# A change to a kernel

A Trainium2 kernel in raw Bass. Each change is traced through the code before it is run; then its result is given, and at the end why.

## The inputs

From the reference program:

~~~python
kernel_name = 'mk_flamingo_gated_d2_seqx_r8_0ed603'
~~~

The reference program's inputs, by name, type and shape:

~~~text
x: float32 [32, 64, 128]
ctx_1024: float32 [32, 64, 128]
mask_Bx1xS2_ik1: int32 [32, 1, 64]
g_xattn: float32 [2]
g_ffn: float32 [2]
L0_ffn_U1: float32 [128, 32]
L0_ffn_V1: float32 [32, 512]
L0_ffn_b1: float32 [512]
L0_ffn_U2: float32 [512, 32]
L0_ffn_V2: float32 [32, 128]
L0_ffn_b2: float32 [128]
L1_xattn_Wq: float32 [128, 128]
L1_xattn_bq: float32 [128]
L1_xattn_Wk: float32 [128, 128]
L1_xattn_bk: float32 [128]
L1_xattn_Wv: float32 [128, 128]
L1_xattn_bv: float32 [128]
L1_xattn_Wo: float32 [128, 128]
L1_xattn_bo: float32 [128]
L1_ffn_in_proj_w: float32 [384, 128]
L1_ffn_in_proj_b: float32 [384]
L1_ffn_out_proj_w: float32 [128, 128]
L1_ffn_out_proj_b: float32 [128]
L1_ffn_ln1_g: float32 [128]
L1_ffn_ln1_b: float32 [128]
L1_ffn_ln2_g: float32 [128]
L1_ffn_ln2_b: float32 [128]
L1_ffn_wg: float32 [128, 8]
L1_ffn_w1: float32 [8, 128, 512]
L1_ffn_b1: float32 [8, 512]
L1_ffn_w2: float32 [8, 512, 128]
L1_ffn_b2: float32 [8, 128]
~~~

## The kernel

This version passes the check below. Parts that the changes do not touch are left out, as marked.

~~~python
from contextlib import ExitStack
import concourse.bass as bass
from concourse import mybir
F32 = mybir.dt.float32
BF16 = mybir.dt.bfloat16
I32 = mybir.dt.int32
I16 = mybir.dt.int16
ALU = mybir.AluOpType
ACT = mybir.ActivationFunctionType
AX_X = mybir.AxisListType.X
P = 128
D = 128
NB, NS = 32, 64
T = NB * NS // P
G = 4
# ... lines 16 to 19 left out
FC = 4
# ... lines 21 to 24 left out
E = 8
CAP = NB * NS // E
# ... lines 27 to 32 left out
A, B, C, SA, LN1, LN2 = range(6)
BQ, BK, BV, IPB, L1G, L1B, FB1, MB1 = 0, 1, 2, 3, 6, 7, 8, 12
NROWS = MB1 + E * FC
(J_CTX0, J_CTX1, J_W, J_CTX2, J_COL, J_KT0, J_VT0, J_CTX3, J_U2, J_U1, J_KT1, J_VT1, J_F1, J_F2,
 J_KT2, J_VT2, J_KT3, J_VT3, J_IP) = range(19)
J_CTX = (J_CTX0, J_CTX1, J_CTX2, J_CTX3)
J_KT = (J_KT0, J_KT1, J_KT2, J_KT3)
J_VT = (J_VT0, J_VT1, J_VT2, J_VT3)
J_W1 = J_IP + 1
J_WC = J_W1 + E
W1_ORDER = [4, 5, 6, 7, 0, 1, 2, 3]
RING = (6, 7, 0, 1, 2, 3)
PAIRS = [(2 * (k // E) + odd, k % E) for step in range(2 * E + E // 2) for odd, k in ((0, step), (1, step - E // 2))
         if 0 <= k < 2 * E]
LAST = [max(i for i, (g, _) in enumerate(PAIRS) if g == group) for group in range(G)]
def opened_by(i):
    return sum(e == 0 for _, e in PAIRS[:i + 1])
# ... lines 50 to 57 stand in the diff
def program(nc, x, ctxt, mask, g_xattn, g_ffn, U1, V1, b1, U2, V2, b2,
            Wq, bq, Wk, bk, Wv, bv, Wo, bo,
            ipw, ipb, opw, opb, ln1g, ln1b, ln2g, ln2b, wg, w1, mb1, w2, mb2, out):
    with ExitStack() as ctx:
        def sb(name, shape, dt=F32):
            return ctx.enter_context(nc.sbuf_tensor(name, shape, dt))
        def sem(name):
            return ctx.enter_context(nc.semaphore(name))
        def row(v):
            return v.rearrange("(o n) -> o n", o=1)
        def spread(ap, k):
            return ap.unsqueeze(1).to_broadcast([P, k, ap.shape[1]])
# ... lines 70 to 93 left out
        vo = sb("vo", [P, T, D])
# ... lines 95 to 103 left out
        v1 = sb("v1", [R, FC * P])
        u2 = sb("u2", [P, FC, R])
# ... lines 106 to 112 left out
        wgs = sb("wgs", [P, E])
        w1s = sb("w1s", [P, E, FC * P])
        w2s = sb("w2s", [P, E, FC, D])
        w1T = sb("w1T", [P, E, FC, P])
# ... lines 117 to 120 left out
        wc = sb("wc", [P, E, D])
        b1z = sb("b1z", [P, FC, E * (E + 1)])
        mb2s = sb("mb2s", [E, D])
        c8 = sb("c8", [E, D])
# ... lines 125 to 131 left out
        hT = sb("hT", [P, FC, T * P])
# ... lines 133 to 145 left out
        lsh, lexp, oh, ranked = (prob[:, 2 * i:2 * i + 2, :].rearrange("p a (b e) -> p (a b) e", e=E)
# ... lines 147 to 150 left out
        rank8 = sb("rank8", [P, E])
        best = sb("best", [P, T])
        chosen = sb("chosen", [P, T, E], BF16)
        kept = sb("kept", [P, T, E], BF16)
        kept0 = sb("kept0", [P, T])
        keptT = kmT[0:E, :]
# ... lines 157 to 162 left out
        ld_x = [sem(f"ld_x{g}") for g in range(G)]
        ld_ctx = [sem(f"ld_ctx{g}") for g in range(G)]
        ld_mask, ld_w, ld_rows, ld_gate, ld_bo = (sem(n) for n in ("ld_mask", "ld_w", "ld_rows", "ld_gate", "ld_bo"))
        ld_ffn, ld_b2, ld_ip, ld_bc, ld_moe = (sem(n) for n in ("ld_ffn", "ld_b2", "ld_ip", "ld_bc", "ld_moe"))
        ld_w1, ld_w2 = sem("ld_w1"), sem("ld_w2")
        stored = sem("stored")
        pool_own = sem("pool_own")
        ident_ready, moe_const = sem("ident_ready"), sem("moe_const")
        prep_filled, prep_taken, k_masked, v_masked, vo_ready, c8_ready, c8_filled = (
            sem(n) for n in ("prep_filled", "prep_taken", "k_masked", "v_masked", "vo_ready", "c8_ready", "c8_filled"))
        gates_ready, bo_ready = sem("gates_ready"), sem("bo_ready")
        mbias_ready = sem("mbias_ready")
        dve_own = sem("dve_own")
        stats_ready, rstd_ready, norm_ready = (
            [sem(f"{n}{s}") for s in range(6)] for n in ("stats_ready", "rstd_ready", "norm_ready"))
        xT_filled, xT_ready = ([sem(f"{n}{s}") for s in range(4)] for n in ("xT_filled", "xT_ready"))
        vo_filled = sem("vo_filled")
        score_filled, negmax_ready, prob_a, prob_c, shifted, exped = (
            sem(n) for n in ("score_filled", "negmax_ready", "prob_a", "prob_c", "shifted", "exped"))
        probT_filled, probT_ready, pv_filled, x1_ready, x3_ready = (
            sem(n) for n in ("probT_filled", "probT_ready", "pv_filled", "x1_ready", "x3_ready"))
        h_filled, h_ready, ffn_filled, xb2_ready = (
            sem(n) for n in ("h_filled", "h_ready", "ffn_filled", "xb2_ready"))
        qc_filled, qc_ready = sem("qc_filled"), sem("qc_ready")
        qd_filled, qd_ready, kd_filled, kd_ready, vd_filled, vd_ready = (
            sem(n) for n in ("qd_filled", "qd_ready", "kd_filled", "kd_ready", "vd_filled", "vd_ready"))
        sd_filled, sd_shifted, sd_exped, pdT_ready, od_filled, od_ready, op_filled, xr_ready = (
            sem(n) for n in ("sd_filled", "sd_shifted", "sd_exped", "pdT_ready", "od_filled", "od_ready",
                             "op_filled", "xr_ready"))
        hatT_filled, y1T_ready, y1_ready, lg_filled, lsh_ready, lexp_ready, chosen_ready, count_filled = (
            sem(n) for n in ("hatT_filled", "y1T_ready", "y1_ready", "lg_filled", "lsh_ready", "lexp_ready",
                             "chosen_ready", "count_filled"))
        b1z_cleared = sem("b1z_cleared")
        last_hat_ready = sem("last_hat_ready")
        kept_ready, keptT_filled, keptT_ready, gate_ready, kept0_ready = (
            sem(n) for n in ("kept_ready", "keptT_filled", "keptT_ready", "gate_ready", "kept0_ready"))
        expert_filled, opened, selected, bias_filled, gb_ready, y1b_ready, xf_ready, res_ready = (
            sem(n) for n in ("expert_filled", "opened", "selected", "bias_filled", "gb_ready", "y1b_ready", "xf_ready",
                             "res_ready"))
        def tiles(g):
            return range(g * TG, (g + 1) * TG)
        def grp(g):
            return slice(g * TG, (g + 1) * TG)
        def key_cols(batch):
            c = (batch // 8 * TG + batch % 4) * P + batch % 8 // 4 * KEYS
            return slice(c, c + KEYS)
        def slot(t):
            return t // TG * TG + t % 2 * 2 + t % TG // 2
        block = ctx.enter_context(nc.Block())
        @block.sync
        def _(sp):
# ... lines 214 to 216 left out
            for g in range(G):
                sp.dma_start(x0[:, grp(g), :], xv[:, grp(g), :]).then_inc(ld_x[g], 16)
                for h in range(2):
                    sp.dma_start(ctxv[h * KEYS:(h + 1) * KEYS, grp(g), :], cv[g, h, :, :, :]).then_inc(ld_ctx[g], 16)
                if g == 0:
                    sp.dma_start(mrow[:, :], mask.rearrange("b o s -> o (b s)")).then_inc(ld_mask, 16)
            for i, w in enumerate((Wk, Wv, Wq, Wo)):
                sp.dma_start(w_rows[:, i, :], w).then_inc(ld_w, 16)
            for i, v in ((BQ, bq), (BK, bk), (BV, bv), (L1G, ln1g), (L1B, ln1b)):
                sp.dma_start(rows[i:i + 1, :], row(v)).then_inc(ld_rows, 16)
            sp.dma_start(rows[IPB:IPB + 3, :], ipb.rearrange("(i n) -> i n", n=D)).then_inc(ld_rows, 16)
            sp.dma_start(rows[FB1:FB1 + FC, :], b1.rearrange("(i n) -> i n", n=P)).then_inc(ld_rows, 16)
            sp.dma_start(rows[MB1:MB1 + E * FC, :], mb1.rearrange("e (c n) -> (e c) n", n=P)).then_inc(ld_rows, 16)
            sp.dma_start(gates_in[:, 0:2], row(g_xattn).to_broadcast([P, 2])).then_inc(ld_gate, 16)
            sp.dma_start(gates_in[:, 2:4], row(g_ffn).to_broadcast([P, 2])).then_inc(ld_gate, 16)
            sp.dma_start(u1[:, :], U1).then_inc(ld_ffn, 16)
            sp.dma_start(v1[:, :], V1).then_inc(ld_ffn, 16)
            sp.dma_start(u2[:, :, :], U2.rearrange("(c f) r -> f c r", f=P)).then_inc(ld_ffn, 16)
            sp.dma_start(v2[:, :], V2).then_inc(ld_ffn, 16)
            sp.dma_start(b2g[:, :], row(b2).to_broadcast([P, D])).then_inc(ld_b2, 16)
            sp.dma_start(bo16[:, :], row(bo).to_broadcast([P, D])).then_inc(ld_bo, 16)
            sp.dma_start(ip_rows[:, 0:3, :], ipw.rearrange("(i e) d -> e i d", i=3)).then_inc(ld_ip, 16)
            sp.dma_start(ip_rows[:, 3, :], opw).then_inc(ld_ip, 16)
            sp.dma_start(w1s[:, :, :], w1.rearrange("e d f -> d e f")).then_inc(ld_w1, 16)
            sp.dma_start(w2s[:, :, :, :], w2.rearrange("e (c f) d -> f e c d", f=P)).then_inc(ld_w2, 16)
            for dst, v in ((vbb, ipb[2 * D:3 * D]), (obb, opb), (l1gb, ln1g), (l1bb, ln1b), (l2gb, ln2g), (l2bb, ln2b)):
                sp.dma_start(dst[:, :], row(v).to_broadcast([P, D])).then_inc(ld_bc, 16)
            sp.dma_start(wgs[:, :], wg).then_inc(ld_moe, 16)
            sp.dma_start(mb2s[:, :], mb2).then_inc(ld_moe, 16)
            for g in range(G):
                sp.wait_ge(res_ready, g + 1)
                sp.dma_start(ov[:, grp(g), :], res[:, grp(g), :]).then_inc(stored, 16)
            sp.wait_ge(stored, 16 * G)
        (S_XA, S_SCORE_A, S_PT_A, S_PV_A, S_XB, S_HIDDEN, S_OUT_B, S_XC, S_Q, S_SCORE_C, S_PT_C, S_PV_C, S_XD,
         S_QK) = range(14)
        STEPS = G + S_QK
        def has(g):
            return 0 <= g < G
        @block.gpsimd
        def _(pool):
            own = [0]
            def after(ins):
                own[0] += 1
                ins.then_inc(pool_own, 1)
                pool.wait_ge(pool_own, own[0])
            nc.gpsimd.memset(minus_half[:, :], -0.5)
# ... lines 263 to 266 left out
            def rsqrt(s, g):
                pool.wait_ge(stats_ready[s], g + 1)
                nc.gpsimd.tensor_tensor(rstd[:, grp(g)], veps[:, grp(g)], minus_half[:, :],
                                        ALU.pow).then_inc(rstd_ready[s], 1)
# ... lines 271 to 275 left out
            def mask_heads(buf, jobs, g):
                pool.wait_ge(prep_taken, jobs[g] + 1)
# ... lines 278 to 280 left out
            def add_b2(g):
                pool.wait_ge(x1_ready, g + 1)
                nc.gpsimd.tensor_tensor(xb2[:, grp(g), :], x1[:, grp(g), :], spread(b2g[:, :], TG),
                                        ALU.add).then_inc(xb2_ready, 1)
            def final_base(g):
                pool.wait_ge(x3_ready, g + 1)
# ... lines 287 to 292 left out
            for g in range(G):
                rsqrt(A, g)
# ... lines 295 to 302 left out
            for s in range(STEPS):
                if has(s - S_PV_C):
                    rsqrt(SA, s - S_PV_C)
                if has(s - S_OUT_B):
                    rsqrt(C, s - S_OUT_B)
                if has(s - S_PV_A):
                    rsqrt(B, s - S_PV_A)
# ... lines 310 to 317 left out
                if has(s - S_HIDDEN):
                    mask_heads(kmT, J_KT, s - S_HIDDEN)
                if s == S_XC + 2:
# ... lines 321 to 323 left out
                if has(s - S_PV_C):
                    final_base(s - S_PV_C)
                if has(s - S_XD):
                    self_base(s - S_XD)
# ... lines 328 to 330 left out
            nc.gpsimd.iota(rank8[:, :], pattern=[[-1, E]], base=E, channel_multiplier=0,
                           allow_small_or_imprecise_dtypes=True).then_inc(moe_const, 1)
            for g in range(G):
                rsqrt_shift(LN1, g)
            for g in range(G):
                if g < G - 1:
                    pool.wait_ge(norm_ready[LN1], g + 1)
                else:
                    pool.wait_ge(last_hat_ready, 1)
                after(nc.gpsimd.tensor_tensor(y1[:, grp(g), :], hat[:, grp(g), :], spread(l1gb[:, :], TG), ALU.mult))
                nc.gpsimd.tensor_tensor(y1[:, grp(g), :], y1[:, grp(g), :], spread(l1bb[:, :], TG),
                                        ALU.add).then_inc(y1_ready, 1)
            pool.wait_ge(moe_const, 4)
            for g in range(G):
                pool.wait_ge(gb_ready, g + 1)
# ... lines 346 to 357 stand in the diff
        def _(act):
            def take(j, dst, src, **kw):
                act.wait_ge(prep_filled, j + 1)
                fn = ACT.Identity if kw else ACT.Copy
                nc.scalar.activation(dst, src, fn, **kw).then_inc(prep_taken, 1)
            def job(j):
                return ps[:, job_bank(j), :]
            def take_w1(i):
                take(J_W1 + i, w1T[:, W1_ORDER[i], :, :], job(J_W1 + i).rearrange("p (c n) -> p c n", c=FC))
            def take_wc(i):
                e = W1_ORDER[2 * i]
                take(J_WC + i, wc[:, e:e + 2, :], job(J_WC + i)[:, 0:2 * D].rearrange("p (e n) -> p e n", e=2))
# ... lines 370 to 390 left out
            def gelu(g, c):
                act.wait_ge(h_filled, g * FC + c + 1)
                nc.scalar.activation(hT[:, c, g * GT:(g + 1) * GT], ps[:, 4 + c % 2, :], ACT.Gelu_apprx_tanh,
                                     bias=col[:, FB1 + c:FB1 + c + 1], scale=1.0).then_inc(h_ready, 1)
            def exp_a(g):
                act.wait_ge(negmax_ready, g + 1)
                for i in range(TG):
                    q = g * TG + i
                    ins = nc.scalar.activation(prob[:, q, :], ps[:, g, i * KEYS:(i + 1) * KEYS], ACT.Exp,
                                               bias=negmax[:, q:q + 1], scale=SCALE_A, accum_out=ssum[:, q, 0:1])
                ins.then_inc(prob_a, 1)
# ... lines 402 to 407 left out
                nc.scalar.activation(dst[:, :, 8 * g:8 * g + 8], ps[:, bank, :].rearrange("p (n l) -> p n l", n=N),
                                     ACT.Identity, bias=col[:, IPB + which:IPB + which + 1], scale=1.0).then_inc(done, 1)
            def take_heads(g):
                act.wait_ge(od_filled, g + 1)
                for k in range(4):
                    ins = nc.scalar.activation(
                        oT[:, :, 16 * g:16 * g + 16].rearrange("p l (q k) -> p k q l", k=4)[:, k],
                        ps[:, 4 + k, 0:P].rearrange("p (q l) -> p q l", q=TG), ACT.Copy)
                ins.then_inc(od_ready, 1)
            def take_hatT(g):
                act.wait_ge(hatT_filled, g + 1)
# ... lines 419 to 424 stand in the diff
                if has(s - S_XD):
                    take_xT_by_n(s - S_XD)
                if has(s - S_PT_C):
                    take_probT(1, s - S_PT_C)
                if has(s - S_Q):
                    g = s - S_Q
                    act.wait_ge(qc_filled, g + 1)
                    nc.scalar.activation(qcT[:, g * GT:(g + 1) * GT], ps[:, g, :], ACT.Identity,
# ... lines 433 to 438 stand in the diff
                    for c in range(FC):
                        gelu(s - S_HIDDEN, c)
                if has(s - S_XB):
                    take_xT(B, s - S_XB)
                if has(s - S_PT_A):
                    take_probT(0, s - S_PT_A)
# ... lines 445 to 451 stand in the diff
                if s == 2:
                    act.wait_ge(prep_filled, J_COL + 1)
                    act.wait_ge(b1z_cleared, 1)
                    nc.scalar.activation(b1z[:, :, :].rearrange("p c (e k) -> p e c k", k=E + 1)[:, :, :, 0],
                                         job(J_COL)[:, MB1:MB1 + E * FC].rearrange("p (e c) -> p e c", c=FC), ACT.Copy)
                    take(J_COL, col[:, :], job(J_COL)[:, 0:NROWS])
                    act.wait_ge(ld_gate, 32)
                    nc.scalar.activation(gates[:, :], gates_in[:, :], ACT.Tanh).then_inc(gates_ready, 1)
                    act.wait_ge(prep_taken, J_COL + 1)
                    take_kt(0)
                    take_vt(0)
                if s == 3:
                    take(J_U2, u2T, job(J_U2)[0:R, :])
                    take(J_U1, u1T, job(J_U1)[0:R, 0:P])
                    take_kt(1)
                    take_vt(1)
                if s == 4:
                    take(J_F1, f1, job(J_F1))
                    take(J_F2, f2, job(J_F2).rearrange("p (c n) -> p c n", c=FC))
# ... lines 471 to 492 stand in the diff
            normalise(LN1, 2, xr, hat)
            for g in range(1, G):
                take_hatT(g)
            act.wait_ge(lsh_ready, 1)
            nc.scalar.activation(lexp[:, :, :], lsh[:, :, :], ACT.Exp).then_inc(lexp_ready, 1)
            def open_sum(g):
                act.wait_ge(expert_filled, PAIRS.index((g, 0)) + 1)
                act.wait_ge(kept0_ready, 1)
                for t in tiles(g):
                    ins = nc.scalar.activation(acc[:, t, :], ps[:, RING[PAIRS.index((g, 0)) % len(RING)],
                                                                t % TG * P:(t % TG + 1) * P], ACT.Copy,
                                               scale=kept0[:, t:t + 1])
                ins.then_inc(opened, 1)
            for g in range(G):
                if g == 0:
                    open_sum(0)
# ... lines 509 to 522 stand in the diff
        @block.tensor
        def _(pe):
            def mm(o, lhsT, rhs, start=True, stop=True):
                return nc.tensor.matmul(o, lhsT, rhs, start=start, stop=stop)
            def job(j):
                if job_before(j):
                    pe.wait_ge(prep_taken, job_before(j))
                return ps[:, job_bank(j), :]
            def transpose4(dst, src):
                for i in range(4):
                    ins = nc.tensor.transpose(dst[:, i * P:(i + 1) * P], src(i), ident[:, :])
                return ins
# ... lines 535 to 544 left out
            def prob_values(k, g, values):
                pe.wait_ge(probT_ready, k * G + g + 1)
                for t in tiles(g):
                    i, half = t % 2, t % TG // 2
                    for b in range(2):
                        j = g * TG + (2 * (t % TG) + b) % TG
                        ins = mm(ps[64 * b:64 * b + 64, 6 if half else g, i * P:(i + 1) * P],
                                 probT[64 * half:64 * half + 64, g, i, 64 * b:64 * b + 64],
                                 values[64 * half:64 * half + 64, j, :])
                ins.then_inc(pv_filled, 1)
            def w1_job(i):
                transpose4(job(J_W1 + i), lambda c: w1s[:, W1_ORDER[i], c * P:(c + 1) * P]).then_inc(prep_filled, 1)
            def wc_job(j):
                o = job(J_WC + j)
                pe.wait_ge(ld_w2, 16)
                pe.wait_ge(prep_taken, J_W1 + 2 * (j + 1))
                for i in range(2):
                    e = W1_ORDER[2 * j + i]
                    for c in range(FC):
                        ins = mm(o[:, i * P:(i + 1) * P], w1T[:, e, c, :], w2s[:, e, c, :],
                                 start=(c == 0), stop=(c == FC - 1))
                ins.then_inc(prep_filled, 1)
# ... lines 567 to 588 left out
                        ins = mm(ps[64 * b:64 * b + 64, g, c:c + KEYS],
                                 qcT[:, t * P + 64 * b:t * P + 64 * b + 64], kmT[:, key_cols(2 * t + b)])
                ins.then_inc(score_filled, 1)
            def values_out(g):
                pe.wait_ge(v_masked, g + 1)
                if g == 0:
                    pe.wait_ge(prep_taken, J_IP)
                else:
                    pe.wait_ge(vo_ready, g)
                for i in range(TG):
                    c = (g * TG + i) * P
                    ins = mm(ps[:, 7, i * P:(i + 1) * P], vmT[:, c:c + P], wT[:, 3, :])
# ... lines 601 to 607 stand in the diff
            def ffn_out(g):
                pe.wait_ge(h_ready, (g + 1) * FC)
                for i in range(TG):
                    t = g * TG + i
                    for c in range(FC):
                        ins = mm(ps[:, g, i * P:(i + 1) * P], hT[:, c, t * P:(t + 1) * P], f2[:, c, :],
                                 start=(c == 0), stop=(c == FC - 1))
# ... lines 615 to 620 stand in the diff
                    mm(ps[:, g, :], ipT[:, 0, :], xnl[:, :, 8 * g:8 * g + 8]).then_inc(qd_filled, 1)
                    if g == 0:
                        pe.wait_ge(vo_ready, G)
# ... lines 624 to 637 stand in the diff
                    scores_c(s - S_SCORE_C)
                if has(s - S_Q):
# ... lines 640 to 645 stand in the diff
                    ffn_out(s - S_OUT_B)
                if has(s - S_HIDDEN):
                    g = s - S_HIDDEN
                    pe.wait_ge(xT_ready[B], g + 1)
                    for c in range(FC):
                        hidden(g, c)
                    values_out(g)
                if has(s - S_XB):
                    x_transposes(B, s - S_XB)
                if has(s - S_PV_A):
                    g = s - S_PV_A
                    if g > 0:
                        pe.wait_ge(x1_ready, g)
                    prob_values(0, g, ctxv)
                if has(s - S_PT_A):
                    prob_transposes(0, s - S_PT_A)
                if has(s - S_SCORE_A):
                    scores_a(s - S_SCORE_A)
# ... lines 664 to 670 left out
                if s == 2:
                    pe.wait_ge(ld_rows, 16 * 8)
                    nc.tensor.transpose(job(J_COL)[:, 0:NROWS], rows[:, :], ident[0:NROWS, 0:NROWS]).then_inc(prep_filled, 1)
                    pe.wait_ge(prep_taken, J_W + 1)
                    kt_job(0)
                    vt_job(0)
                if s == 3:
                    pe.wait_ge(ld_ffn, 16 * 4)
                    o = job(J_U2)
                    for c in range(FC):
# ... lines 681 to 685 left out
                if s == 4:
                    o = job(J_F1)
                    pe.wait_ge(prep_taken, J_U1 + 1)
                    mm(o, u1T, v1[:, :]).then_inc(prep_filled, 1)
                    o = job(J_F2)
                    for c in range(FC):
                        ins = mm(o[:, c * P:(c + 1) * P], u2T[:, c * P:(c + 1) * P], v2[:, :])
                    ins.then_inc(prep_filled, 1)
                    pe.wait_ge(prep_taken, J_CTX3 + 1)
                    for g in (2, 3):
                        kt_job(g)
                        vt_job(g)
                if s == S_HIDDEN + G:
                    pe.wait_ge(h_ready, G * FC)
# ... lines 700 to 721 stand in the diff
                    pe.wait_ge(sd_shifted, g)
                for i in range(TG):
                    for k in range(4):
                        n = 4 * (g * TG + i) + k
                        for h in range(H1):
                            hs = slice(HD1 * h, HD1 * h + HD1)
                            ins = mm(ps[L * k:L * k + L, h, i * L:(i + 1) * L], qdT[hs, n, :], kdT[hs, n, :])
                ins.then_inc(sd_filled, 1)
            def head_values(g):
                pe.wait_ge(pdT_ready, g + 1)
                if g == 0:
                    pe.wait_ge(vd_ready, G)
                else:
                    pe.wait_ge(od_ready, g)
                for i in range(TG):
                    for h in range(H1):
                        for k in range(4):
                            ks = slice(L * k, L * k + L)
                            ins = mm(ps[HD1 * h:HD1 * h + HD1, 4 + k, i * L:(i + 1) * L],
                                     vd[ks, g * TG + i, HD1 * h:HD1 * h + HD1],
# ... lines 742 to 759 stand in the diff
                ins.then_inc(op_filled, 1)
            pe.wait_ge(ld_moe, 16 * 2)
            pe.wait_ge(ld_w2, 16)
            def expert(i):
                g, e = PAIRS[i]
                pe.wait_ge(y1T_ready, G if i == 5 else g + 1)
                before = i - len(RING)
                if before >= 0 and PAIRS[before][1] == 0:
                    pe.wait_ge(opened, opened_by(before))
                elif before >= 0:
                    pe.wait_ge(selected, selected_by(before))
                for t in range(TG):
                    c = g * GT + t * P
                    ins = mm(ps[:, RING[i % len(RING)], t * P:(t + 1) * P], y1T[:, c:c + P], wc[:, e, :])
                ins.then_inc(expert_filled, 1)
            def logits(g):
                pe.wait_ge(y1T_ready, g + 1)
                for t in tiles(g):
                    ins = mm(ps[:, 4, t * E:(t + 1) * E], y1T[:, t * P:(t + 1) * P], wgs[:, :])
                return ins
            def c8_terms(first, last):
                for i in range(first, last):
                    e, c = divmod(i, FC)
                    ins = mm(ps[0:E, 5, 0:P], b1z[:, c, e * E:(e + 1) * E], w2s[:, e, c, :],
                             start=(i == 0), stop=(i == E * FC - 1))
# ... lines 785 to 801 stand in the diff
            mm(ps[:, 4, T * E:2 * T * E], tri[:, :], chosen[:, :, :].rearrange("p t e -> p (t e)"), stop=False)
            for t in range(T - 1):
                ins = mm(ps[:, 4, (T + t + 1) * E:2 * T * E], ones[:, :], spread(chosen[:, t, :], T - 1 - t),
                         start=False, stop=(t == T - 2))
            ins.then_inc(count_filled, 1)
            for i in range(2, G * E):
                expert(i)
                g, part = divmod(i - 5, 3)
                if has(g) and part == 0:
                    pe.wait_ge(kept_ready, 1)
                    if g == 0:
                        pe.wait_ge(c8_ready, 1)
                    else:
                        pe.wait_ge(keptT_ready, g)
                    for t in range(TG):
                        ins = mm(ps[0:E, 5, t * P:(t + 1) * P], kept[:, g * TG + t, :], identb[:, :])
# ... lines 818 to 827 left out
        def _(dve):
# ... lines 829 to 875 left out
            def residual_a(g):
# ... lines 877 to 883 left out
                ins.then_inc(x1_ready, 1)
                dve.wait_ge(x1_ready, g + 1)
                statistics(B, g, x1)
            def take_vo(g):
                dve.wait_ge(vo_filled, g + 1)
                dve.wait_ge(bo_ready, 1)
                nc.vector.tensor_tensor(vo[:, grp(g), :], ps[:, 7, :].rearrange("p (t n) -> p t n", n=D),
                                        spread(bo16[:, :], TG), ALU.add).then_inc(vo_ready, 1)
# ... lines 892 to 918 left out
            def residual_c(g):
# ... lines 920 to 924 left out
                ins.then_inc(x3_ready, 1)
                dve.wait_ge(x3_ready, g + 1)
# ... lines 927 to 929 left out
            dve.wait_ge(ld_mask, 16)
            mask_bias(0)
            normalise(A, 0, x0, xn)
            for s in range(STEPS):
                if has(s - S_PV_C):
                    residual_c(s - S_PV_C)
                if has(s - S_SCORE_C):
                    shift_scores(s - S_SCORE_C)
                if has(s - S_PV_C):
                    normalise(SA, s - S_PV_C, x3, xn)
                if has(s - S_SCORE_C):
# ... lines 941 to 948 stand in the diff
                if has(s + 1):
                    dve.wait_ge(ld_x[s + 1], 16)
                    statistics(A, s + 1, x0)
                    mask_bias(s + 1)
                if has(s - S_SCORE_A):
                    row_maxima(s - S_SCORE_A)
                if has(s - S_PV_A):
                    normalise(B, s - S_PV_A, x1, xn)
# ... lines 957 to 963 stand in the diff
            def shift_heads(g):
                dve.wait_ge(sd_filled, g + 1)
                s = ps[:, 0:H1, 0:P].rearrange("p h (i m) -> p h i m", m=L)
                mark(nc.vector.tensor_reduce(mxd[:, :].rearrange("p (h i) -> p h i", h=H1), s, axis=AX_X, op=ALU.max))
                settle()
                if g >= 2:
                    dve.wait_ge(pdT_ready, g - 1)
                nc.vector.tensor_tensor(pd[:, g % 2, :, :].rearrange("p h (i m) -> p h i m", m=L), s,
                                        along(mxd[:, :].rearrange("p (h i) -> p h i", h=H1), L),
                                        ALU.subtract).then_inc(sd_shifted, 1)
            def weigh_heads(g):
                dve.wait_ge(sd_exped, g + 1)
                v = pd[:, g % 2, :, :].rearrange("p h (i m) -> p (h i) m", m=L)
                mark(nc.vector.tensor_reduce(sumd[:, g, :], v, axis=AX_X, op=ALU.add))
                settle()
                mark(nc.vector.reciprocal(rsd[:, g, :], sumd[:, g, :]))
                settle()
                mark(nc.vector.tensor_tensor(v, v, along(rsd[:, g, :], L), ALU.mult))
                settle()
                if g >= 2:
# ... lines 984 to 990 stand in the diff
            weigh_heads(G - 1)
            for g in range(G):
                dve.wait_ge(op_filled, g + 1)
                dve.wait_ge(xr_ready, g + 1)
                mark(nc.vector.tensor_tensor(xr[:, grp(g), :], ps[:, g, :].rearrange("p (t n) -> p t n", n=D),
                                             xr[:, grp(g), :], ALU.add))
                settle()
                statistics(LN1, g, xr)
            normalise(LN1, G - 1, xr, hat, last_hat_ready)
            dve.wait_ge(c8_filled, 1)
            dve.wait_ge(ld_moe, 16 * 2)
            nc.vector.tensor_tensor(c8[:, :], ps[0:E, 5, 0:P], mb2s[:, :], ALU.add).then_inc(c8_ready, 1)
            dve.wait_ge(lg_filled, 1)
            l8 = ps[:, 4, 0:T * E].rearrange("p (t e) -> p t e", e=E)
            mark(nc.vector.tensor_reduce(lmax[:, :], l8, axis=AX_X, op=ALU.max))
            settle()
            nc.vector.tensor_tensor(lsh[:, :, :], l8, along(lmax[:, :], E), ALU.subtract).then_inc(lsh_ready, 1)
# ... lines 1008 to 1014 left out
            nc.vector.tensor_tensor(chosen[:, :, :], ranked[:, :, :], along(best[:, :], E),
# ... lines 1016 to 1022 left out
            nc.vector.scalar_tensor_tensor(kept[:, :, :].rearrange("p t e -> p (t e)"), ps[:, 4, T * E:2 * T * E], float(CAP) + 0.5,
# ... lines 1024 to 1035 left out
                                          ps[:, RING[i % len(RING)], :].rearrange("p (t n) -> p t n", n=D)).then_inc(selected, 1)
            def finish_sum(g):
                dve.wait_ge(selected, selected_by(LAST[g]))
                dve.wait_ge(gate_ready, 1)
                dve.wait_ge(y1b_ready, g + 1)
                for t in tiles(g):
                    ins = nc.vector.scalar_tensor_tensor(xr[:, t, :], acc[:, t, :], gate[:, t:t + 1], y1[:, t, :], ALU.mult, ALU.add)
                mark(ins)
                settle()
                statistics(LN2, g, xr)
            dve.wait_ge(kept_ready, 1)
            for i, (_, e) in enumerate(PAIRS):
# ... lines 1048 to 1054 stand in the diff
            dve.wait_ge(moe_const, 1)
            for t in tiles(g):
                ins = nc.vector.scalar_tensor_tensor(hat[:, t, :], xr[:, t, :], mv[:, t, 0:1], l2gb[:, :],
                                                     ALU.subtract, ALU.mult)
            mark(ins)
            settle()
            dve.wait_ge(rstd_ready[LN2], g + 1)
            dve.wait_ge(xf_ready, G)
            for t in tiles(g):
                ins = nc.vector.scalar_tensor_tensor(res[:, t, :], hat[:, t, :], rstd[:, t:t + 1], xf[:, t, :],
                                                     ALU.mult, ALU.add)
            ins.then_inc(res_ready, 1)
_ORDER = ["x", "ctx_1024", "mask_Bx1xS2_ik1", "g_xattn", "g_ffn",
          "L0_ffn_U1", "L0_ffn_V1", "L0_ffn_b1", "L0_ffn_U2", "L0_ffn_V2", "L0_ffn_b2",
          "L1_xattn_Wq", "L1_xattn_bq", "L1_xattn_Wk", "L1_xattn_bk", "L1_xattn_Wv", "L1_xattn_bv",
          "L1_xattn_Wo", "L1_xattn_bo",
          "L1_ffn_in_proj_w", "L1_ffn_in_proj_b", "L1_ffn_out_proj_w", "L1_ffn_out_proj_b",
          "L1_ffn_ln1_g", "L1_ffn_ln1_b", "L1_ffn_ln2_g", "L1_ffn_ln2_b",
          "L1_ffn_wg", "L1_ffn_w1", "L1_ffn_b1", "L1_ffn_w2", "L1_ffn_b2"]
def kernel(**inputs):
    import numpy as np
    import concourse.bacc as bacc
    from concourse.bass_utils import run_bass_kernel_spmd
    nc = bacc.Bacc("TRN2", target_bir_lowering=False, num_devices=1)
    arrays, args = {}, []
    for name in _ORDER:
        a = np.ascontiguousarray(inputs[name])
# ... lines 1082 to 1087 left out
~~~

## The check

Each version is built for the chip and then run in the instruction-level simulator with its race detector on. The run must end, and the outputs must be finite and agree with the reference within bounds. A version can fail by a data race, a semaphore race, a deadlock, NaN or inf, wrong values, a read of memory that it has not written, or a refusal by the build. The simulator fills memory that was never written with NaN and refuses most reads of bytes that still belong to an earlier tile.

## Change 1, to the kernel above

~~~diff
--- before.py
+++ after.py
@@ -50,8 +50,6 @@
 def selected_by(i):
     return i + 1 - opened_by(i)
 def job_bank(j):
-    if j >= J_WC:
-        return (4, 5, 2, 3)[j - J_WC]
     return (4, 5, 7)[j % 3] if j < J_IP else 4 + j % 2
 def job_before(j):
     return max(i + 1 for i in range(-1, j) if i < 0 or job_bank(i) == job_bank(j))
@@ -346,12 +344,12 @@
                 pool.wait_ge(y1_ready, g + 1)
                 nc.gpsimd.tensor_tensor(y1[:, grp(g), :], y1[:, grp(g), :], gb[:, grp(g), :], ALU.add).then_inc(y1b_ready, 1)
             for g in range(G):
-                if g == G - 1:
-                    rsqrt(LN2, g)
-                else:
+                if g < G - 1:
                     rsqrt_shift(LN2, g)
                     pool.wait_ge(norm_ready[LN2], g + 1)
                     after(nc.gpsimd.tensor_tensor(hat[:, grp(g), :], hat[:, grp(g), :], spread(l2gb[:, :], TG), ALU.mult))
+                    if g == G - 2:
+                        rsqrt(LN2, G - 1)
                     nc.gpsimd.tensor_tensor(res[:, grp(g), :], hat[:, grp(g), :], xf[:, grp(g), :],
                                             ALU.add).then_inc(res_ready, 1)
         @block.scalar
@@ -419,6 +417,8 @@
                 nc.scalar.activation(y1T[:, g * GT:(g + 1) * GT], ps[:, g, :], ACT.Identity,
                                      bias=col[:, L1B:L1B + 1], scale=col[:, L1G:L1G + 1]).then_inc(y1T_ready, 1)
             for s in range(STEPS):
+                if s == STEPS - 1:
+                    take_wc(2)
                 if has(s - S_QK):
                     take_proj(qd_filled, qd_ready, s - S_QK, s - S_QK, qdT, 0)
                     take_proj(kd_filled, kd_ready, s - S_QK, 7, kdT, 1)
@@ -433,6 +433,9 @@
                                          bias=col[:, BQ:BQ + 1], scale=1.0).then_inc(qc_ready, 1)
                 if has(s - S_SCORE_C):
                     exp_c(s - S_SCORE_C)
+                if s == S_XC + G - 1:
+                    for i in range(4):
+                        take_w1(i)
                 if has(s - S_XC):
                     take_xT(C, s - S_XC)
                 if has(s - S_HIDDEN):
@@ -445,7 +448,7 @@
                 if has(s):
                     take(J_CTX[s], ctxT[:, s * GT:(s + 1) * GT], job(J_CTX[s]))
                     take_xT(A, s)
-                if has(s - S_SCORE_A):
+                if s < 3 and has(s - S_SCORE_A):
                     exp_a(s - S_SCORE_A)
                 if s == 1:
                     take(J_W, wT[:, :, :], job(J_W).rearrange("p (i n) -> p i n", i=4))
@@ -471,22 +474,23 @@
                     for g in (2, 3):
                         take_kt(g)
                         take_vt(g)
+                if s >= 3 and has(s - S_SCORE_A):
+                    exp_a(s - S_SCORE_A)
                 if s == S_HIDDEN + G:
                     take(J_IP, ipT[:, :, :], job(J_IP).rearrange("p (i n) -> p i n", i=4))
-                if S_OUT_B + G <= s < S_OUT_B + G + 4:
-                    take_w1(2 * (s - S_OUT_B - G))
-                    take_w1(2 * (s - S_OUT_B - G) + 1)
+                if s in (S_XD - 1, S_XD):
+                    take_w1(2 * (s - S_XD + 3))
+                    take_w1(2 * (s - S_XD + 3) + 1)
                 if s in (S_QK + 1, S_QK + 2):
                     take_wc(s - S_QK - 1)
+            take_wc(3)
             for g in range(G):
                 act.wait_ge(sd_shifted, g + 1)
                 v = pd[:, g % 2, :, :]
                 nc.scalar.activation(v, v, ACT.Exp, scale=SCALE_D).then_inc(sd_exped, 1)
                 if g > 0:
                     take_heads(g - 1)
-            take_wc(2)
             take_heads(G - 1)
-            take_wc(3)
             normalise(LN1, 0, xr, hat)
             normalise(LN1, 1, xr, hat)
             take_hatT(0)
@@ -509,14 +513,14 @@
                     open_sum(1)
                 act.wait_ge(keptT_filled, g + 1)
                 nc.scalar.activation(keptT[:, g * GT:(g + 1) * GT], ps[0:E, 5, :], ACT.Copy).then_inc(keptT_ready, 1)
+                if g == 2:
+                    open_sum(2)
                 act.wait_ge(bias_filled, g + 1)
                 act.wait_ge(gate_ready, 1)
                 for t in tiles(g):
                     ins = nc.scalar.activation(gb[:, t, :], ps[:, 4, t % TG * P:(t % TG + 1) * P], ACT.Copy,
                                                scale=gate[:, t:t + 1])
                 ins.then_inc(gb_ready, 1)
-                if g == 1:
-                    open_sum(2)
             open_sum(3)
             for g in range(G - 1):
                 normalise(LN2, g, xr, hat)
@@ -601,7 +605,7 @@
                 ins.then_inc(vo_filled, 1)
             def hidden(g, c):
                 if g == 0 and c < 2:
-                    pe.wait_ge(prep_taken, J_IP)
+                    pe.wait_ge(prep_taken, max(j + 1 for j in range(J_IP) if job_bank(j) == 4 + c))
                 else:
                     pe.wait_ge(h_ready, g * FC + c - 1)
                 mm(ps[:, 4 + c % 2, :], f1[:, c * P:(c + 1) * P], xT[:, g * GT:(g + 1) * GT]).then_inc(h_filled, 1)
@@ -615,6 +619,16 @@
                 ins.then_inc(ffn_filled, 1)
             pe.wait_ge(ident_ready, 2)
             for s in range(STEPS):
+                if has(s - S_PV_C):
+                    g = s - S_PV_C
+                    if g == 0:
+                        pe.wait_ge(vo_ready, G)
+                        pe.wait_ge(x1_ready, G)
+                    else:
+                        pe.wait_ge(x3_ready, g)
+                    prob_values(1, g, vo)
+                if s == STEPS - 1:
+                    wc_job(2)
                 if has(s - S_QK):
                     g = s - S_QK
                     pe.wait_ge(xT_ready[SA], g + 1)
@@ -624,14 +638,6 @@
                     else:
                         pe.wait_ge(kd_ready, g)
                     mm(ps[:, 7, :], ipT[:, 1, :], xnl[:, :, 8 * g:8 * g + 8]).then_inc(kd_filled, 1)
-                if has(s - S_PV_C):
-                    g = s - S_PV_C
-                    if g == 0:
-                        pe.wait_ge(vo_ready, G)
-                        pe.wait_ge(x1_ready, G)
-                    else:
-                        pe.wait_ge(x3_ready, g)
-                    prob_values(1, g, vo)
                 if has(s - S_PT_C):
                     prob_transposes(1, s - S_PT_C)
                 if has(s - S_SCORE_C):
@@ -640,6 +646,9 @@
                     g = s - S_Q
                     pe.wait_ge(xT_ready[C], g + 1)
                     mm(ps[:, g, :], wT[:, 2, :], xT[:, g * GT:(g + 1) * GT]).then_inc(qc_filled, 1)
+                if s == S_XC + G - 1:
+                    for i in range(4):
+                        w1_job(i)
                 if has(s - S_XC):
                     x_transposes(C, s - S_XC)
                 if has(s - S_OUT_B):
@@ -700,22 +709,24 @@
                     pe.wait_ge(ld_ip, 16 * 2)
                     transpose4(job(J_IP), lambda i: ip_rows[:, i, :]).then_inc(prep_filled, 1)
                     pe.wait_ge(ld_w1, 16)
-                if S_OUT_B + G <= s < S_OUT_B + G + 4:
-                    w1_job(2 * (s - S_OUT_B - G))
-                    w1_job(2 * (s - S_OUT_B - G) + 1)
+                if s in (S_XD - 1, S_XD):
+                    w1_job(2 * (s - S_XD + 3))
+                    w1_job(2 * (s - S_XD + 3) + 1)
                 if s in (S_QK + 1, S_QK + 2):
                     wc_job(s - S_QK - 1)
                 if has(s - S_XD):
                     x_transposes(SA, s - S_XD)
+            wc_job(3)
             pe.wait_ge(x3_ready, G)
-            pe.wait_ge(kd_ready, G)
-            pe.wait_ge(prep_taken, J_WC + 2)
-            for g in range(G):
+            pe.wait_ge(prep_taken, J_WC + 4)
+            def self_values(g):
                 for i in range(TG):
                     q = g * TG + i
                     ins = mm(ps[:, 4 + g, i * P:(i + 1) * P], xnl[:, 4 * q:4 * q + 4, :].rearrange("p n l -> p (n l)"),
                              ipT[:, 2, :])
                 ins.then_inc(vd_filled, 1)
+            for g in range(G - 1):
+                self_values(g)
             pe.wait_ge(kd_ready, G)
             def head_scores(g):
                 if g >= 1:
@@ -742,18 +753,15 @@
                                      pdT[ks, g % 2, h, i * L:(i + 1) * L])
                 ins.then_inc(od_filled, 1)
             head_scores(0)
+            self_values(G - 1)
             for g in range(1, G):
                 head_scores(g)
                 head_values(g - 1)
             pe.wait_ge(sd_shifted, G)
-            wc_job(2)
             head_values(G - 1)
-            wc_job(3)
             pe.wait_ge(od_ready, G)
             flat = oT[:, :, :].rearrange("p l n -> p (l n)")
             for g in range(G):
-                if g >= 2:
-                    pe.wait_ge(prep_taken, J_WC + g + 1)
                 for i in range(TG):
                     t = g * TG + i
                     ins = mm(ps[:, g, i * P:(i + 1) * P], flat[:, t * P:(t + 1) * P], ipT[:, 3, :])
@@ -785,17 +793,24 @@
                 if last == E * FC:
                     ins.then_inc(c8_filled, 1)
             pe.wait_ge(prep_taken, J_COL + 1)
-            for g in range(G):
-                c8_terms(8 * g, 8 * (g + 1))
+            def hat_transposes(g):
                 if g < G - 1:
                     pe.wait_ge(norm_ready[LN1], g + 1)
                 else:
                     pe.wait_ge(last_hat_ready, 1)
                 transpose4(ps[:, g, :], lambda i: hat[:, g * TG + i, :]).then_inc(hatT_filled, 1)
-                if g > 0:
-                    logits(g - 1)
+            c8_terms(0, 16)
+            hat_transposes(0)
+            c8_terms(16, 24)
+            hat_transposes(1)
+            logits(0)
+            c8_terms(24, E * FC)
+            hat_transposes(2)
+            logits(1)
+            hat_transposes(3)
+            logits(2)
             expert(0)
-            logits(G - 1).then_inc(lg_filled, 1)
+            logits(3).then_inc(lg_filled, 1)
             expert(1)
             pe.wait_ge(moe_const, 4)
             pe.wait_ge(chosen_ready, 1)
@@ -941,8 +956,9 @@
                     weigh_scores(s - S_SCORE_C)
                 if has(s - S_OUT_B):
                     residual_b(s - S_OUT_B)
-                    take_vo(s - S_OUT_B)
                     normalise(C, s - S_OUT_B, x2, xn)
+                if has(s - S_HIDDEN):
+                    take_vo(s - S_HIDDEN)
                 if has(s - S_PV_A):
                     row_factors(s - S_PV_A)
                     residual_a(s - S_PV_A)
@@ -957,7 +973,7 @@
                 if has(s + 1):
                     normalise(A, s + 1, x0, xn)
             dve.wait_ge(ld_bc, 16 * 6)
-            for g in range(G):
+            def take_values(g):
                 dve.wait_ge(vd_filled, g + 1)
                 nc.vector.tensor_tensor(vd[:, grp(g), :], ps[:, 4 + g, :].rearrange("p (i n) -> p i n", n=D),
                                         spread(vbb[:, :], TG), ALU.add).then_inc(vd_ready, 1)
@@ -984,7 +1000,10 @@
                     dve.wait_ge(od_filled, g - 1)
                 nc.vector.transpose(pdT[:, g % 2, :, :].rearrange("p h n -> p (h n)"),
                                     pd[:, g % 2, :, :].rearrange("p h n -> p (h n)")).then_inc(pdT_ready, 1)
+            for g in range(G - 1):
+                take_values(g)
             shift_heads(0)
+            take_values(G - 1)
             for g in range(1, G):
                 weigh_heads(g - 1)
                 shift_heads(g)
@@ -1048,7 +1067,7 @@
                 if e > 0:
                     select(i)
                 for g in range(G - 1):
-                    if i == LAST[g] + 2:
+                    if i == LAST[g] + 1:
                         finish_sum(g)
             g = G - 1
             finish_sum(g)
~~~

### Trace

1. Hunks in order.
 - job_bank: W2·W1 jobs 27–30 lose banks 4,5,2,3 and take 4+j%2.
 - Pool LN2: `rsqrt(LN2, G - 1)` moves between the multiply and the add of g=2.
 - ACT: take_wc(2) at the top of s=16; take_w1(0..3) at s=10; exp_a placed later for s>=3; take_w1(4..7) at s=11,12; take_wc(3) after the loop; open_sum(2) inside g=2.
 - PE: `hidden` start wait; prob_values(1,g) first in a step; wc_job(2), w1_job, wc_job(3) moved to match; self_values split and one `kd_ready` wait gone; wc waits gone from the output projection; c8/hat/logits reordered.
 - DVE: take_vo one step earlier; take_values(3) after shift_heads(0); finish_sum at LAST[g]+1.

2. Job banks. J_IP=18, J_W1=19, J_WC=27. Job 18 is bank 4; 19..26 are 5,4,5,4,5,4,5,4; 27..30 are 5,4,5,4. job_before gives 17 for job 19, 26 for 27, 27 for 28, 28 for 29, 29 for 30: each is the taking of the preceding tenant. Gelu reads of banks 4 and 5 end before s=9's `pe.wait_ge(h_ready, G * FC)`, ahead of J_IP and every w1 job. Banks close.

3. Does job order agree on both engines? With S_XC=7, S_XD=12, S_QK=13, STEPS=17: J_IP at s=9, w1 0–3 at s=10, 4,5 at 11 (2*(11-12+3)=4), 6,7 at 12, wc 0,1 at 14,15, wc 2 at 16, wc 3 after. ACT has the same sequence, so prep_filled and prep_taken keep job numbers. At s=10 PE runs prob_transposes(1, 0), scores_c(1), qc(2), four w1 jobs, x_transposes(C,3). ACT runs take_probT(1, 0), qc(2), exp_c(1), four takes, take_xT(C,3). w1_job(2) needs 20 taken, which ACT supplies by take_w1(0) before anything later is needed. At s=16 both have wc 2 before QK(3). wc_job(2) also waits 19+6=25, so its w1T blocks are written; wc_job(3) waits 27. `ld_w1` is awaited at s=9 and `ld_w2` in wc_job. No cycle.

4. `hidden` at g=0: bank 4's last early job is 15, wait 16; bank 5's is 16, wait 17. Formerly 18. Is an operand lost by the weaker wait? f1 and f2 are jobs 12 and 13, taken by 14, and xT_ready[B] is awaited. Bank 7's job 17 still precedes values_out(0) through `pe.wait_ge(prep_taken, J_IP)`. Closed.

5. exp_a for s=3,4 follows the takes of that step. PE's prob_transposes(0,2) at s=4 needs exp_a(2), which ACT issues at s=3; the s=3 takes need only PE's s=3 jobs. exp_a(3) is likewise ACT s=4, while PE's s=4 jobs wait for takes, not for it. DVE row_maxima(3) at s=4 supplies negmax. No loop.

6. take_vo(0) now sits on DVE at s=5, before residual_a(2). It needs PE values_out(0) at s=5, hence v_masked 1, from Pool. Pool's s=5 opens with rsqrt(B,2), waiting stats_ready[B] 3 from residual_a(2), which is behind take_vo(0). Is the V mask of g=0 behind that rsqrt? The V masking and the bo_ready lines are left out. The printed S_HIDDEN block holds only `mask_heads(kmT, J_KT, s - S_HIDDEN)`, so nothing printed places the V mask at s=5. If it runs at s=4 or sooner, Pool passes it after rsqrt(B,1), fed by residual_a(1) at DVE s=4. Then take_vo(1) at s=6 follows residual_b(0), and v_masked 2 comes from Pool s=5 or sooner. The cycle is possible but not shown by printed lines.

7. The rest of take_vo: bank 7 is refilled only after `pe.wait_ge(vo_ready, g)`; gelu and hidden of s=5 need nothing later on DVE. kd still waits vo_ready G. Closed.

8. prob_values(1,g) ahead of QK: at s=13, g=2 waits x3_ready 2, from DVE s=12, and the probT of ACT s=12. It writes banks 2 and 6; qd(0) and kd(0) use 0 and 7. Both waits for g=0 travel with the block. Closed.

9. self_values: banks 4,5 are freed by prep_taken 31, and bank 6's prob_values reader by x3_ready G. Without the first kd_ready wait, bank 7 could be hit while ACT reads kd; but self_values(3), the only bank 7 writer, follows the retained `pe.wait_ge(kd_ready, G)`. xnl is complete since QK(3) waited xT_ready[SA] 4. On DVE, take_values(3) follows shift_heads(0), matching head_scores(0) then self_values(3). head_values(0) waits vd_ready 4 before it overwrites banks 4–7.

10. Output projection banks 0–3: wc no longer touches 2 and 3, and `sd_shifted` G covers the score readers, so the removed wait guarded a tenant that is gone. wc reaches the experts after prep_taken 31.

11. c8 stays a single ordered group in bank 5: 0–16, 16–24, 24–32, start at 0 and stop at 31. Hat transposes use banks 0–3, logits bank 4, with disjoint columns. logits(1) waits y1T 2, and hat_transposes(1) was issued before it. Experts 2–4 enter banks 0–2 after logits(0..2) saw those transposes drained; expert(5) waits G.

12. Expert tail. PAIRS puts group openings at 0,5,12,21 and LAST at 10,19,26,31. open_sum(2) needs expert 12. Expert 12 needs selected_by(6)=5, met by selects 1,2,3,4,6. It does not need gb(2), and keptT_ready 3 is posted before open_sum(2). Expert 18 needs opened 3, much later. finish_sum(0) at i=11 waits selected_by(10)=9; ten have been issued by then. Its y1b 1 needs gb(0), reached by ACT before open_sum(2). At i=20 and 27 it needs gb(1) and gb(2), whose PE work lies near i=9 and i=12–13. The bias lines are left out, but the shown cadence has no cycle.

13. Pool rsqrt(LN2,3) waits stats 4 from finish_sum(3), which needs y1b 4, already issued by Pool. DVE does not wait for res_ready. The add for g=2 only waits longer. The `after` on the multiply still orders its read of hat. rstd_ready[LN2] still reaches 4 last.

14. Weighing: no printed line shows an unordered access or a cycle. The riskiest new access is self_values(3) into bank 7, closed by the kept `pe.wait_ge(kd_ready, G)`. The residual risk is a hang at take_vo(0) through left-out Pool lines. The forecast is a pass.

Verdict before the run: it passes the check (chance of passing: 85 in 100).

### Result

The version failed with a semaphore race.

~~~text
SemaphoreRace: SP (I-102) waits for semaphore $215 res_ready >= 3, which can be met by Pool (I-291) (incremented it to 3) and also by DVE (I-2824) (incremented it to 4): on hardware the wait may pass after either.
~~~

## Trying a fix

SP's wait for `res_ready` 3, before it stores group 2, should count three Pool adds. DVE also increments `res_ready`, for group 3; the message numbers that increment 4. Before the change, `rsqrt(LN2, 3)` came after Pool's group 2 add, so DVE, waiting for `rstd_ready[LN2]` 4, was ordered behind it. The moved `rsqrt(LN2, G - 1)` now releases DVE before that add. Two adds plus DVE's increment can reach 3 while `res` of group 2 is unwritten. The repair can separate the counts or order the increments. A DVE wait on `res_ready` 3 would put the last result behind the add again, so a semaphore for group 3 keeps the early rsqrt. No other printed semaphore shows this slip.

~~~diff
--- before.py
+++ after.py
@@ -193,4 +193,5 @@
         b1z_cleared = sem("b1z_cleared")
         last_hat_ready = sem("last_hat_ready")
+        last_res_ready = sem("last_res_ready")
         kept_ready, keptT_filled, keptT_ready, gate_ready, kept0_ready = (
             sem(n) for n in ("kept_ready", "keptT_filled", "keptT_ready", "gate_ready", "kept0_ready"))
@@ -243,5 +244,8 @@
             sp.dma_start(mb2s[:, :], mb2).then_inc(ld_moe, 16)
             for g in range(G):
-                sp.wait_ge(res_ready, g + 1)
+                if g < G - 1:
+                    sp.wait_ge(res_ready, g + 1)
+                else:
+                    sp.wait_ge(last_res_ready, 1)
                 sp.dma_start(ov[:, grp(g), :], res[:, grp(g), :]).then_inc(stored, 16)
             sp.wait_ge(stored, 16 * G)
@@ -1083,5 +1087,5 @@
                 ins = nc.vector.scalar_tensor_tensor(res[:, t, :], hat[:, t, :], rstd[:, t:t + 1], xf[:, t, :],
                                                      ALU.mult, ALU.add)
-            ins.then_inc(res_ready, 1)
+            ins.then_inc(last_res_ready, 1)
 _ORDER = ["x", "ctx_1024", "mask_Bx1xS2_ik1", "g_xattn", "g_ffn",
           "L0_ffn_U1", "L0_ffn_V1", "L0_ffn_b1", "L0_ffn_U2", "L0_ffn_V2", "L0_ffn_b2",
~~~

`res_ready` then has only Pool's three increments, in Pool order, and SP waits for 1, 2 and 3 of them. Group 3's store waits for DVE's single increment of `last_res_ready`. No engine gains a dependency, so no cycle arises. One more semaphore is taken, which likely fits. The main risk is a second race among the many other moved instructions that this message hid. Chance of passing: 81 in 100.

The patched version passed the check.

The run confirms that the patched version passes the simulator check with its race detector; it was not run on a chip. The patch cures the fault: `res_ready` counts Pool's adds alone, and DVE's result has its own counter. No wait between DVE and Pool is added, and the early `rsqrt(LN2, G - 1)` stays, so only one more semaphore is spent. No run tested the other hunks alone.

## Why change 1 failed

The deciding rule lies behind the message: an increment that a wait does not count, but that could also meet it in place of one that it counts, must be ordered after that wait, or after the increments that the wait counts. DVE's increment was ordered after neither SP's wait for 3 nor Pool's third increment. Before the change, Pool's program order and DVE's wait on `rstd_ready[LN2]` ordered the two.

A chip could be harmed: SP could store `res` of group 2 before Pool's add has written it, since no other wait guards that store. No run measured how often.

The trace in hindsight. Step 13 went wrong: "DVE does not wait for res_ready. The add for g=2 only waits longer." The first of these sentences is true, but the step asked whether DVE waits on `res_ready`, not whether DVE increments it. The second is false: the add does not only wait longer, it also loses its place ahead of DVE's increment. Asking what puts DVE's `ins.then_inc(res_ready, 1)` after Pool's third increment leads to `rstd_ready[LN2]`, whose producer step 1 itself lists as moved.

Step 14's "no printed line shows an unordered access" is false for the same reason, and its riskiest access was the wrong one.

The residual hang of step 6 at take_vo(0) did not occur: the patched version keeps `take_vo(s - S_HIDDEN)` and passes. The job banks of step 2 and the `PAIRS` positions and `selected_by` counts of step 12 recount correctly.

To carry over. When an instruction that signals another engine moves ahead of one that increments a counter, list every engine that increments that counter. For each wait below the final count, check that every increment it does not count is ordered after the wait or after the increments it does count.
